# A change to a kernel

A Trainium2 kernel in Tile for eight cores. Each change is traced through the code before it is run; then its result is given, and at the end why.

## The inputs

From the reference program:

~~~python
kernel_name = 'mk_macaron_d1_jaxref_r8_71a774'
~~~

The reference program's inputs, by name, type and shape, before any split over the cores:

~~~text
L0_attn_x: bfloat16 [2, 2048, 256]
L0_attn_conv_w: bfloat16 [3, 256, 192]
L0_attn_conv_b: bfloat16 [192]
L0_attn_wq: bfloat16 [64, 8, 64]
L0_attn_bq: bfloat16 [8, 64]
L0_attn_wk: bfloat16 [64, 8, 64]
L0_attn_bk: bfloat16 [8, 64]
L0_attn_wv: bfloat16 [64, 8, 64]
L0_attn_bv: bfloat16 [8, 64]
L0_attn_wo: bfloat16 [8, 64, 64]
L0_attn_bo: bfloat16 [64]
L0_attn_proj_w: bfloat16 [64, 256]
L0_attn_proj_b: bfloat16 [256]
L0_ffn_gate_up_proj: bfloat16 [8, 352, 256]
L0_ffn_down_proj: bfloat16 [8, 256, 176]
L0_ffn_router_w: bfloat16 [8, 256]
~~~

## The kernel

This version passes the check below. Lines that stand in the diff are not repeated here, as marked.

~~~python
import numpy as np
import concourse.bass as bass
import concourse.tile as tile
from concourse import mybir
BF = mybir.dt.bfloat16
FH = mybir.dt.float16
F32 = mybir.dt.float32
ACTF = mybir.ActivationFunctionType
ALU = mybir.AluOpType
AX = mybir.AxisListType
GROUPS = [list(range(8))]
def input_shard_spec():
    return {"L0_attn_x": ("core_a", ("core_b", "hbm"), None)}
def kernel(tc, ins, outs):
    nc = tc.nc
    V, S, G, T, DS = nc.vector, nc.scalar, nc.gpsimd, nc.tensor, nc.sync
    ins = {k: v[tuple(slice(None) for _ in v.shape)] for k, v in ins.items()}
    x = ins["L0_attn_x"]
    out = outs[0][:, :, :]
    with tc.sbuf_pool(name="const", bufs=1) as cp, \
            tc.sbuf_pool(name="work", bufs=2) as wp, \
# ... lines 22 to 52 stand in the diff
        pbn = cp.tile([1, 256], BF, name="pbn")
        with nc.allow_non_contiguous_dma(reason="small bias columns"):
            DS.dma_start(out=bqv[:, 0, :], in_=ins["L0_attn_bq"].rearrange("h k -> (h k)").rearrange("(c p) -> p c", p=128))
            DS.dma_start(out=bqv[:, 1, :], in_=ins["L0_attn_bv"].rearrange("h k -> (h k)").rearrange("(c p) -> p c", p=128))
            cbs = ins["L0_attn_conv_b"]
            DS.dma_start(out=cb[0:64, 0:1], in_=cbs[64:128].unsqueeze(1))
            DS.dma_start(out=cb[64:128, 0:1], in_=cbs[64:128].unsqueeze(1))
            DS.dma_start(out=cb[0:64, 1:2], in_=cbs[0:64].unsqueeze(1))
            DS.dma_start(out=cb[64:128, 1:2], in_=cbs[128:192].unsqueeze(1))
            DS.dma_start(out=bo[:], in_=ins["L0_attn_bo"].unsqueeze(1))
            DS.dma_start(out=pbn[:], in_=ins["L0_attn_proj_b"].unsqueeze(0))
        pid = DS.partition_id()
        selt = np.zeros((8, 8), np.float32)
        for r in range(8):
            if r % 4:
                selt[r, r - 1] = 1.0
# ... lines 69 to 157 stand in the diff
                V.max(out=m8[:, t, :], in_=lg[:, t, :])
            df = wp.tile([128, n], F32, tag="df" + tag, name="df")
            V.tensor_tensor(out=df[:], in0=m8[:, :, 0], in1=m8[:, :, 1], op=ALU.subtract)
            th = wp.tile([128, n], F32, tag="th" + tag, name="th")
            S.activation(out=th[:], in_=df[:], func=ACTF.Tanh, scale=0.5)
            hi = wp.tile([128, n], F32, tag="hi" + tag, name="hi")
            V.tensor_scalar(out=hi[:], in0=th[:], scalar1=0.5, scalar2=None, op0=ALU.mult)
            lo = wp.tile([128, n], F32, tag="lo" + tag, name="lo")
            V.tensor_scalar(out=lo[:], in0=th[:], scalar1=-0.25, scalar2=0.25, op0=ALU.mult, op1=ALU.add)
            bc = lambda a: a.unsqueeze(2).broadcast_to([128, n, 8])
            g1 = wp.tile([128, n, 8], F32, tag="g1" + tag, name="g1")
            V.tensor_tensor(out=g1[:], in0=lg[:], in1=bc(m8[:, :, 0]), op=ALU.is_ge)
            g2 = wp.tile([128, n, 8], F32, tag="g2" + tag, name="g2")
            V.tensor_tensor(out=g2[:], in0=lg[:], in1=bc(m8[:, :, 1]), op=ALU.is_ge)
            V.tensor_tensor(out=g1[:], in0=g1[:], in1=bc(hi[:]), op=ALU.mult)
            V.tensor_tensor(out=g1[:], in0=g1[:], in1=bc(lo[:]), op=ALU.add)
            cwt = wp.tile([128, n, 8], FH, tag="cwt" + tag, name="cwt")
            V.tensor_tensor(out=cwt[:], in0=g1[:], in1=g2[:], op=ALU.mult)
            pt = ps([8, n, 128], FH, "t", 2)
            for t in range(n):
                T.transpose(pt[:, t, :], cwt[:, t, :], idh[:])
            cT = wp.tile([8, n * 128], FH, tag="cT" + tag, name="cT")
            V.tensor_copy(out=cT[:], in_=pt[:].rearrange("e t p -> e (t p)"))
            px = ps([128, n * 128], F32, "t", 2)
            T.matmul(px[:], lhsT=selT[:].rearrange("e a b -> e (a b)"), rhs=cT[:], start=True, stop=True)
# ... lines 183 to 415 stand in the diff
~~~

## The check

Each version is built for the chip and then run in the instruction-level simulator with its race detector on. The run must end, and the outputs must be finite and agree with the reference within bounds. A version can fail by a data race, a semaphore race, a deadlock, NaN or inf, wrong values, a read of memory that it has not written, or a refusal by the build. The simulator fills memory that was never written with NaN and refuses most reads of bytes that still belong to an earlier tile. Tile gives a tile its slot at its first write; tiles of one tag take their slots in the order in which the code first writes them, while other ready work may be reordered; a deadlock over slots is found when the kernel is built.

## Change 1, to the kernel above

~~~diff
--- before.py
+++ after.py
@@ -22,31 +22,55 @@
             tc.psum_pool(name="ps", bufs=1) as pp:
         def ps(shape, dt, tag, bufs):
             return pp.tile(shape, dt, tag=tag, bufs=bufs, name="ps_" + tag)
-        xs = cp.tile([128, 4, 256], BF, name="xs")
-        DS.dma_start(out=xs[:], in_=x.rearrange("a (t p) d -> p (a t) d", p=128))
+        wz = cp.tile([128, 512], BF, name="wz")
+        V.memset(wz[:], 0.0)
+        def ident(dt, name):
+            t = cp.tile([128, 128], dt, name=name)
+            G.memset(t[:], 0.0)
+            G.affine_select(out=t[:], in_=t[:], compare_op=ALU.not_equal, fill=1.0, base=0,
+                            pattern=[[-1, 128]], channel_multiplier=1)
+            return t
+        idb = ident(BF, "idb")
+        idh = ident(FH, "idh")
+        mh = cp.tile([128, 2], F32, name="mh")
+        V.memset(mh[:], -0.5)
+        xv = x.rearrange("a (t p) d -> p (a t) d", p=128)
+        xs = [None] * 4
+        xh = []
+        for half in (1, 0):
+            t = cp.tile([128, 2, 256], BF, name="xs%d" % half)
+            (DS if half else S).dma_start(out=t[:], in_=xv[:, half * 2:half * 2 + 2, :])
+            xs[half * 2], xs[half * 2 + 1] = t[:, 0, :], t[:, 1, :]
+        gsrc = ins["L0_ffn_gate_up_proj"].rearrange("e r d -> (e r d)").rearrange("(s p f) -> p s f", s=2, p=128)
+        wn = []
+        JC = [(0, 3), (3, 6), (6, 9), (9, 11)]
+        def load_wn(c):
+            a, b = JC[c]
+            t = cp.tile([128, 2, (b - a) * 256], BF, name="wn%d" % c)
+            (DS, S)[c % 2].dma_start(out=t[:], in_=gsrc[:, :, a * 256:b * 256])
+            wn.append(t)
+        load_wn(0)
         rwn = cp.tile([8, 256], BF, name="rwn")
         S.dma_start(out=rwn[:], in_=ins["L0_ffn_router_w"])
-        wn = cp.tile([128, 2, 11 * 256], BF, name="wn")
-        gsrc = ins["L0_ffn_gate_up_proj"].rearrange("e r d -> (e r d)").rearrange("(s p f) -> p s f", s=2, p=128)
-        for s in range(2):
-            for c in range(2):
-                lo, hi = (0, 6 * 256) if c == 0 else (6 * 256, 11 * 256)
-                (DS if s == 0 else S).dma_start(out=wn[:, s, lo:hi], in_=gsrc[:, s, lo:hi])
-        dn = cp.tile([128, 2, 8, 176], BF, name="dn")
+        load_wn(1)
+        wqkv = cp.tile([64, 3, 512], BF, name="wqkv")
+        won = cp.tile([128, 4, 64], BF, name="won")
+        pw = cp.tile([64, 256], BF, name="pw")
+        for i, n in enumerate(("wq", "wk", "wv")):
+            DS.dma_start(out=wqkv[:, i, :], in_=ins["L0_attn_" + n].rearrange("d h k -> d (h k)"))
+        load_wn(2)
+        load_wn(3)
+        S.dma_start(out=won[:], in_=ins["L0_attn_wo"].rearrange("h k o -> (h k) o").rearrange("(c p) o -> p c o", p=128))
+        S.dma_start(out=pw[:], in_=ins["L0_attn_proj_w"])
+        dn = []
         for dt in range(2):
-            DS.dma_start(out=dn[:, dt, :, :],
-                         in_=ins["L0_ffn_down_proj"][:, dt * 128:(dt + 1) * 128, :].rearrange("e p h -> p e h"))
+            t = cp.tile([128, 8, 176], BF, name="dn%d" % dt)
+            DS.dma_start(out=t[:], in_=ins["L0_ffn_down_proj"][:, dt * 128:(dt + 1) * 128, :].rearrange("e p h -> p e h"))
+            dn.append(t[:].rearrange("p e h -> p (e h)"))
         cw = cp.tile([128, 3, 2, 192], BF, name="cw")
         for t in range(3):
             DS.dma_start(out=cw[:, t, :, :],
                          in_=ins["L0_attn_conv_w"][t, :, :].rearrange("(k p) c -> p k c", p=128))
-        wqkv = cp.tile([64, 3, 512], BF, name="wqkv")
-        for i, n in enumerate(("wq", "wk", "wv")):
-            DS.dma_start(out=wqkv[:, i, :], in_=ins["L0_attn_" + n].rearrange("d h k -> d (h k)"))
-        won = cp.tile([128, 4, 64], BF, name="won")
-        DS.dma_start(out=won[:], in_=ins["L0_attn_wo"].rearrange("h k o -> (h k) o").rearrange("(c p) o -> p c o", p=128))
-        pw = cp.tile([64, 256], BF, name="pw")
-        DS.dma_start(out=pw[:], in_=ins["L0_attn_proj_w"])
         bqv = cp.tile([128, 2, 4], BF, name="bqv")
         cb = cp.tile([128, 2], BF, name="cb")
         bo = cp.tile([64, 1], BF, name="bo")
@@ -69,89 +93,68 @@
         seld = nc.inline_tensor(selt, name="halo_sel")
         hsel = cp.tile([128, 8], F32, name="hsel")
         DS.dma_start(out=hsel[:], in_=seld[bass.ds(pid, 1), :].partition_broadcast(128))
-        def ident(dt, name):
-            t = cp.tile([128, 128], dt, name=name)
-            G.memset(t[:], 0.0)
-            G.affine_select(out=t[:], in_=t[:], compare_op=ALU.not_equal, fill=1.0, base=0,
-                            pattern=[[-1, 128]], channel_multiplier=1)
-            return t
-        idb = ident(BF, "idb")
-        idh = ident(FH, "idh")
-        mh = cp.tile([128, 4], F32, name="mh")
-        V.memset(mh[:], -0.5)
+        pwm = ps([128, 512], F32, "t", 2)
+        for i in range(6):
+            T.matmul(pwm[:], lhsT=wz[:, 0:128], rhs=wz[:], start=True, stop=True)
+        def ln_stats(src, tag):
+            n = len(src)
+            st = wp.tile([128, n, 6], F32, tag="st" + tag, name="st", bufs=3)
+            mv = wp.tile([128, n, 2], F32, tag="mv" + tag, name="mv", bufs=3)
+            for t in range(n):
+                V.bn_stats(out=st[:, t, :], in_=src[t])
+                V.bn_aggr(out=mv[:, t, :], in_=st[:, t, :])
+            ve = wp.tile([128, n], F32, tag="ve" + tag, name="ve", bufs=3)
+            V.tensor_scalar(out=ve[:], in0=mv[:, :, 1], scalar1=1e-5, scalar2=None, op0=ALU.add)
+            rs = wp.tile([128, n], F32, tag="rs" + tag, name="rs", bufs=3)
+            G.tensor_tensor(out=rs[:], in0=ve[:], in1=mh[:, 0:n], op=ALU.pow)
+            return mv, rs
+        def norm(src, mv, rs, t, tag):
+            h = wp.tile([128, 256], FH, tag="h" + tag, name="h", bufs=3)
+            V.tensor_scalar(out=h[:], in0=src, scalar1=mv[:, t, 0:1], scalar2=rs[:, t:t + 1],
+                            op0=ALU.subtract, op1=ALU.mult)
+            return h
+        def transpose_h(h):
+            pt = ps([128, 2, 128], FH, "t", 2)
+            for k in range(2):
+                T.transpose(pt[:, k, :], h[:, k * 128:(k + 1) * 128], idh[:])
+            return pt
+        h1T = [cp.tile([128, 2, 256], FH, name="h1T%d" % i) for i in range(2)]
+        xT = cp.tile([128, 2, 512], BF, name="xT")
+        lnx = [None, None]
+        for half in (1, 0):
+            lnx[half] = ln_stats([xs[half * 2], xs[half * 2 + 1]], "a%d" % half)
+            for c in range(2):
+                pt = transpose_h(norm(xs[half * 2 + c], lnx[half][0], lnx[half][1], c, "a"))
+                S.copy(out=h1T[half][:, :, c * 128:(c + 1) * 128], in_=pt[:])
         selT = cp.tile([8, 8, 16], FH, name="selT")
         G.memset(selT[:], 0.0)
         G.affine_select(out=selT[:], in_=selT[:], compare_op=ALU.not_equal, fill=1.0, base=0,
                         pattern=[[-1, 8], [0, 16]], channel_multiplier=1)
-        mq = cp.tile([128, 128], BF, name="mq")
-        G.memset(mq[:], 0.0)
-        G.affine_select(out=mq[:], in_=mq[:], compare_op=ALU.is_ge, fill=-1e9, base=0,
-                        pattern=[[-1, 128]], channel_multiplier=1)
-        ms = cp.tile([128, 128], BF, name="ms")
-        G.memset(ms[:], 0.0)
-        G.affine_select(out=ms[:], in_=ms[:], compare_op=ALU.is_ge, fill=-1e9, base=0,
-                        pattern=[[1, 128]], channel_multiplier=-1)
-        onez = cp.tile([128, 2, 128], BF, name="onez")
-        G.memset(onez[:], 0.0)
-        G.memset(onez[:, 0, 0:64], 1.0)
-        G.memset(onez[:, 1, 64:128], 1.0)
         onesb = cp.tile([128, 128], BF, name="onesb")
         V.memset(onesb[:], 1.0)
-        kbd = cp.tile([128, 4, 2, 128], FH, name="kbd")
-        G.memset(kbd[:], 0.0)
-        vz = cp.tile([128, 4, 2, 128], FH, name="vz")
-        G.memset(vz[:], 0.0)
-        wqT = cp.tile([128, 4, 128], BF, name="wqT")
-        G.memset(wqT[:], 0.0)
-        wkT = cp.tile([128, 4, 2, 64], BF, name="wkT")
-        G.memset(wkT[:], 0.0)
-        wvT = cp.tile([128, 4, 2, 64], BF, name="wvT")
-        G.memset(wvT[:], 0.0)
-        def ln_stats(src, tag):
-            n = src.shape[1]
-            st = wp.tile([128, n, 6], F32, tag="st" + tag, name="st")
-            mv = wp.tile([128, n, 2], F32, tag="mv" + tag, name="mv")
-            for t in range(n):
-                V.bn_stats(out=st[:, t, :], in_=src[:, t, :])
-                V.bn_aggr(out=mv[:, t, :], in_=st[:, t, :])
-            ve = wp.tile([128, n], F32, tag="ve" + tag, name="ve")
-            V.tensor_scalar(out=ve[:], in0=mv[:, :, 1], scalar1=1e-5, scalar2=None, op0=ALU.add)
-            rs = wp.tile([128, n], F32, tag="rs" + tag, name="rs")
-            G.tensor_tensor(out=rs[:], in0=ve[:], in1=mh[:, 0:n], op=ALU.pow)
-            return mv, rs
-        rwT = cp.tile([128, 2, 8], BF, name="rwT")
-        pt = ps([128, 2, 8], BF, "t", 2)
-        for k in range(2):
-            T.transpose(pt[:, k, :], rwn[:, k * 128:(k + 1) * 128], idb[0:8, 0:8])
-        V.tensor_copy(out=rwT[:], in_=pt[:])
-        xT = cp.tile([128, 2, 512], BF, name="xT")
-        for k in range(2):
-            pt = ps([128, 512], BF, "t", 2)
-            for t in range(4):
-                T.transpose(pt[:, t * 128:(t + 1) * 128], xs[:, t, k * 128:(k + 1) * 128], idb[:])
-            S.copy(out=xT[:, k, :], in_=pt[:])
-        wT = cp.tile([128, 11, 2, 2, 128], BF, name="wT")
-        dT = cp.tile([128, 11, 256], BF, name="dT")
+        wT = [cp.tile([128, 2, 2, 128], BF, name="wT%d" % j) for j in range(11)]
+        dT = [cp.tile([128, min(4, 11 - j), 256], BF, name="dT%d" % j) for j in (0, 4, 8)]
         def wt_transpose(j):
             pt = ps([128, 2, 2, 128], BF, "t", 2)
+            w = wn[j // 3]
+            o = (j % 3) * 256
             for k in range(2):
                 for s in range(2):
-                    T.transpose(pt[:, k, s, :], wn[:, s, j * 256 + k * 128:j * 256 + (k + 1) * 128], idb[:])
+                    T.transpose(pt[:, k, s, :], w[:, s, o + k * 128:o + (k + 1) * 128], idb[:])
             src = pt[:].rearrange("p k s (e g q) -> p g (k s e) q", g=2, q=16)
-            dst = wT[:, j, :, :, :].rearrange("p g k (e q) -> p g (k e) q", q=16)
+            dst = wT[j][:].rearrange("p g k (e q) -> p g (k e) q", q=16)
             if j % 2:
                 S.copy(out=dst, in_=src)
             else:
                 V.tensor_copy(out=dst, in_=src)
-        def dn_transpose(j0, n):
+        def dn_transpose(i):
+            n = min(4, 11 - i * 4)
             pt = ps([128, n, 2, 128], BF, "t", 2)
             for jj in range(n):
                 for dt in range(2):
-                    src = dn[:, dt, :, :].rearrange("p e h -> p (e h)")
-                    T.transpose(pt[:, jj, dt, :], src[:, bass.DynSlice(j0 + jj, 128, 11)], idb[:])
-            (S.copy if j0 % 8 else V.tensor_copy)(
-                out=dT[:, j0:j0 + n, :].rearrange("p j d -> p (j d)"),
-                in_=pt[:].rearrange("p j t d -> p (j t d)"))
+                    T.transpose(pt[:, jj, dt, :], dn[dt][:, bass.DynSlice(i * 4 + jj, 128, 11)], idb[:])
+            (S.copy if i % 2 else V.tensor_copy)(
+                out=dT[i][:].rearrange("p j d -> p (j d)"), in_=pt[:].rearrange("p j t d -> p (j t d)"))
         def router(lg, n, tag):
             m8 = wp.tile([128, n, 8], F32, tag="m8" + tag, name="m8")
             for t in range(n):
@@ -183,233 +186,267 @@
             cwx = wp.tile([128, n * 128], FH, tag="cwx" + tag, name="cwx")
             S.copy(out=cwx[:], in_=px[:])
             return cwx
-        def ffn(hT, cwx, tag):
-            act = wp.tile([128, 11, 256], FH, tag="act", name="act")
+        def gate_up(hT, cwx, tag, before=None, after=None):
+            act = [wp.tile([128, min(2, 11 - j0), 256], FH, tag="act%d" % j0, name="act") for j0 in range(0, 11, 2)]
+            silus = []
             for j0 in range(0, 11, 2):
+                if before is not None:
+                    before(j0)
                 n = min(2, 11 - j0)
                 pg = ps([128, n, 256], F32, "g", 2)
                 pu = ps([128, n, 256], F32, "u", 2)
                 for pt, g in ((pg, 0), (pu, 1)):
                     for jj in range(n):
                         for k in range(2):
-                            T.matmul(pt[:, jj, :], lhsT=wT[:, j0 + jj, g, k, :], rhs=hT[:, k, :],
+                            T.matmul(pt[:, jj, :], lhsT=wT[j0 + jj][:, g, k, :], rhs=hT[:, k, :],
                                      start=(k == 0), stop=(k == 1))
                 sg = wp.tile([128, 2, 256], FH, tag="sg", name="sg", bufs=3)
-                S.activation(out=sg[:, 0:n, :], in_=pg[:], func=ACTF.Silu)
-                su = wp.tile([128, 2, 256], FH, tag="su", name="su", bufs=3)
+                silus.append(S.activation(out=sg[:, 0:n, :], in_=pg[:], func=ACTF.Silu))
+                su = wp.tile([128, 2, 256], FH, tag="su", name="su", bufs=4)
                 V.tensor_tensor(out=su[:, 0:n, :], in0=sg[:, 0:n, :], in1=pu[:], op=ALU.mult)
                 cb_ = cwx.unsqueeze(1).broadcast_to([128, n, 256])
-                G.tensor_tensor(out=act[:, j0:j0 + n, :], in0=su[:, 0:n, :], in1=cb_, op=ALU.mult)
-            return act
+                (G if j0 in (0, 4, 6) else V).tensor_tensor(out=act[j0 // 2][:], in0=su[:, 0:n, :], in1=cb_, op=ALU.mult)
+            return act, silus
         def down(act, c):
             pd = ps([128, 256], F32, "d", 2)
             for j in range(11):
-                T.matmul(pd[:], lhsT=act[:, j, c * 128:(c + 1) * 128], rhs=dT[:, j, :],
+                T.matmul(pd[:], lhsT=act[j // 2][:, j % 2, c * 128:(c + 1) * 128], rhs=dT[j // 4][:, j % 4, :],
                          start=(j == 0), stop=(j == 10))
             return pd
-        def transpose_h(h, hT, blk, c0):
-            pt = ps([128, 2, 128], FH, "t", 2)
+        rwT = cp.tile([128, 2, 8], BF, name="rwT")
+        def first_router():
+            pt = ps([128, 2, 8], BF, "t", 2)
             for k in range(2):
-                T.transpose(pt[:, k, :], h[:, k * 128:(k + 1) * 128], idh[:])
-            S.copy(out=hT[:, :, c0:c0 + 128], in_=pt[:])
-        def norm(src, mv, rs, t, tag):
-            h = wp.tile([128, 256], FH, tag="h" + tag, name="h", bufs=3)
-            V.tensor_scalar(out=h[:], in0=src, scalar1=mv[:, t, 0:1], scalar2=rs[:, t:t + 1],
-                            op0=ALU.subtract, op1=ALU.mult)
-            return h
-        mv1, rs1 = ln_stats(xs[:], "a")
-        h1T = cp.tile([128, 2, 512], FH, name="h1T")
-        for t in range(4):
-            transpose_h(norm(xs[:, t, :], mv1, rs1, t, "a"), h1T, t, t * 128)
-        pl = ps([128, 5, 8], F32, "t", 2)
-        for k in range(2):
-            T.matmul(pl[:, 4, :], lhsT=onesb[:], rhs=rwT[:, k, :], start=(k == 0), stop=(k == 1))
-        for t in range(4):
+                T.transpose(pt[:, k, :], rwn[:, k * 128:(k + 1) * 128], idb[0:8, 0:8])
+            V.tensor_copy(out=rwT[:], in_=pt[:])
             for k in range(2):
-                T.matmul(pl[:, t, :], lhsT=xT[:, k, t * 128:(t + 1) * 128], rhs=rwT[:, k, :],
-                         start=(k == 0), stop=(k == 1))
-        csw = cp.tile([128, 8], F32, name="csw")
-        V.tensor_copy(out=csw[:], in_=pl[:, 4, :])
-        lg = wp.tile([128, 4, 8], F32, name="lg")
-        V.tensor_tensor(out=lg[:], in0=mv1[:, :, 0:1].broadcast_to([128, 4, 8]),
-                        in1=csw[:].unsqueeze(1).broadcast_to([128, 4, 8]), op=ALU.mult)
-        V.tensor_tensor(out=lg[:], in0=pl[:, 0:4, :], in1=lg[:], op=ALU.subtract)
-        V.tensor_tensor(out=lg[:], in0=lg[:], in1=rs1[:].unsqueeze(2).broadcast_to([128, 4, 8]), op=ALU.mult)
-        cwx1 = router(lg, 4, "a")
-        for j in range(11):
-            wt_transpose(j)
-        for j0 in range(0, 11, 4):
-            dn_transpose(j0, min(4, 11 - j0))
-        for i, dst in ((0, wqT), (1, wkT), (2, wvT)):
-            pt = ps([128, 4, 64], BF, "t", 2)
-            for c in range(4):
-                T.transpose(pt[:, c, :], wqkv[:, i, c * 128:(c + 1) * 128], idb[0:64, 0:64])
-            if i == 0:
-                V.tensor_copy(out=dst[:, :, 0:64], in_=pt[:])
-            else:
-                V.tensor_copy(out=dst[0:64, :, 0, :], in_=pt[0:64, :, :])
-                V.tensor_copy(out=dst[64:128, :, 1, :], in_=pt[64:128, :, :])
-        pt = ps([64, 4, 128], BF, "t", 2)
-        for c in range(4):
-            T.transpose(pt[:, c, :], won[:, c, :], idb[:])
-        woT = cp.tile([64, 4, 128], BF, name="woT")
-        V.tensor_copy(out=woT[:], in_=pt[:])
+                pt = ps([128, 512], BF, "t", 2)
+                for t in range(4):
+                    T.transpose(pt[:, t * 128:(t + 1) * 128], xs[t][:, k * 128:(k + 1) * 128], idb[:])
+                S.copy(out=xT[:, k, :], in_=pt[:])
+            pl = ps([128, 5, 8], F32, "t", 2)
+            for k in range(2):
+                T.matmul(pl[:, 4, :], lhsT=onesb[:], rhs=rwT[:, k, :], start=(k == 0), stop=(k == 1))
+            for t in range(4):
+                for k in range(2):
+                    T.matmul(pl[:, t, :], lhsT=xT[:, k, t * 128:(t + 1) * 128], rhs=rwT[:, k, :],
+                             start=(k == 0), stop=(k == 1))
+            csw = cp.tile([128, 8], F32, name="csw")
+            V.tensor_copy(out=csw[:], in_=pl[:, 4, :])
+            lg = wp.tile([128, 4, 8], F32, name="lg")
+            for hh in range(2):
+                sl = slice(hh * 2, hh * 2 + 2)
+                mv, rs = lnx[hh]
+                V.tensor_tensor(out=lg[:, sl, :], in0=mv[:, :, 0:1].broadcast_to([128, 2, 8]),
+                                in1=csw[:].unsqueeze(1).broadcast_to([128, 2, 8]), op=ALU.mult)
+                V.tensor_tensor(out=lg[:, sl, :], in0=pl[:, sl, :], in1=lg[:, sl, :], op=ALU.subtract)
+                V.tensor_tensor(out=lg[:, sl, :], in0=lg[:, sl, :], in1=rs[:].unsqueeze(2).broadcast_to([128, 2, 8]), op=ALU.mult)
+            return router(lg, 4, "a")
+        wqT = cp.tile([128, 4, 128], BF, name="wqT")
+        wkT = cp.tile([128, 4, 2, 64], BF, name="wkT")
+        wvT = cp.tile([128, 4, 2, 64], BF, name="wvT")
         am = cp.tile([128, 4, 128], FH, name="am")
-        pa = ps([128, 4, 128], F32, "t", 2)
-        for c in range(4):
-            T.matmul(pa[:, c, :], lhsT=wqT[:, c, :], rhs=wkT[:, c, :, :].rearrange("p a b -> p (a b)"),
-                     start=True, stop=True)
-        S.activation(out=am[:], in_=pa[:], func=ACTF.Copy, scale=0.125)
         ub = cp.tile([128, 4], F32, name="ub")
-        pu_ = ps([128, 4], F32, "t", 2)
-        for c in range(4):
-            T.matmul(pu_[:, c:c + 1], lhsT=wkT[:, c, :, :].rearrange("p a b -> p (a b)"), rhs=bqv[:, 0, c:c + 1],
-                     start=True, stop=True)
-        V.tensor_scalar(out=ub[:], in0=pu_[:], scalar1=0.125, scalar2=None, op0=ALU.mult)
         wop = cp.tile([128, 4, 256], FH, name="wop")
         bm = cp.tile([128, 4, 256], FH, name="bm")
-        for hh in range(2):
-            pt = ps([128, 2, 256], F32, "t", 2)
-            for c in range(2):
-                T.matmul(pt[:, c, :], lhsT=woT[:, hh * 2 + c, :], rhs=pw[:], start=True, stop=True)
-            S.copy(out=wop[:, hh * 2:hh * 2 + 2, :], in_=pt[:])
-        for hh in range(2):
-            pt = ps([128, 2, 256], F32, "t", 2)
-            for c in range(2):
-                T.matmul(pt[:, c, :], lhsT=wvT[:, hh * 2 + c, :, :].rearrange("p a b -> p (a b)"),
-                         rhs=wop[:, hh * 2 + c, :], start=True, stop=True)
-            S.copy(out=bm[:, hh * 2:hh * 2 + 2, :], in_=pt[:])
-        pc = ps([128, 256], F32, "t", 2)
-        for c in range(4):
-            T.matmul(pc[:], lhsT=bqv[:, 1, c:c + 1].broadcast_to([128, 128]), rhs=wop[:, c, :],
-                     start=(c == 0), stop=False)
-        T.matmul(pc[:], lhsT=bo[:].broadcast_to([64, 128]), rhs=pw[:], start=False, stop=False)
-        T.matmul(pc[:], lhsT=onesb[0:1, :], rhs=pbn[:], start=False, stop=True)
         cst = cp.tile([128, 256], F32, name="cst")
-        V.tensor_copy(out=cst[:], in_=pc[:])
         cbf = cp.tile([128, 2], F32, name="cbf")
-        V.tensor_copy(out=cbf[:], in_=cb[:])
         cwa = cp.tile([128, 3, 2, 2, 2, 64], BF, name="cwa")
-        G.tensor_copy(out=cwa[:, :, :, 0, 0, :], in_=cw[:, :, :, 64:128])
-        G.tensor_copy(out=cwa[:, :, :, 0, 1, :], in_=cw[:, :, :, 64:128])
-        G.tensor_copy(out=cwa[:, :, :, 1, 0, :], in_=cw[:, :, :, 0:64])
-        G.tensor_copy(out=cwa[:, :, :, 1, 1, :], in_=cw[:, :, :, 128:192])
-        x1 = cp.tile([128, 4, 256], F32, name="x1")
-        xr = cp.tile([128, 4, 256], F32, name="xr")
-        x2 = cp.tile([128, 4, 256], F32, name="x2")
-        h2T = cp.tile([128, 2, 514], FH, name="h2T")
-        h3T = cp.tile([128, 2, 512], FH, name="h3T")
-        def ffn1_half(half):
-            a = ffn(h1T[:, :, half * 256:(half + 1) * 256], cwx1[:, half * 256:(half + 1) * 256], "a")
+        kbd = [cp.tile([128, 2, 128], FH, name="kbd%d" % b) for b in range(4)]
+        vb = [cp.tile([128, 65], FH, name="vb%d" % b) for b in range(4)]
+        mq = cp.tile([128, 128], BF, name="mq")
+        ms = cp.tile([128, 128], BF, name="ms")
+        def attn_consts():
+            for t in (wqT, wkT, wvT):
+                G.memset(t[:], 0.0)
+            for b in range(4):
+                G.memset(kbd[b][:], 0.0)
+                G.memset(vb[b][:, 64:65], 1.0)
+            G.memset(mq[:], 0.0)
+            G.affine_select(out=mq[:], in_=mq[:], compare_op=ALU.is_ge, fill=-1e9, base=0,
+                            pattern=[[-1, 128]], channel_multiplier=1)
+            G.memset(ms[:], 0.0)
+            G.affine_select(out=ms[:], in_=ms[:], compare_op=ALU.is_ge, fill=-1e9, base=0,
+                            pattern=[[1, 128]], channel_multiplier=-1)
+        def attn_fold():
+            for i, dst in ((0, wqT), (1, wkT), (2, wvT)):
+                pt = ps([128, 4, 64], BF, "t", 2)
+                for c in range(4):
+                    T.transpose(pt[:, c, :], wqkv[:, i, c * 128:(c + 1) * 128], idb[0:64, 0:64])
+                if i == 0:
+                    V.tensor_copy(out=dst[:, :, 0:64], in_=pt[:])
+                else:
+                    V.tensor_copy(out=dst[0:64, :, 0, :], in_=pt[0:64, :, :])
+                    V.tensor_copy(out=dst[64:128, :, 1, :], in_=pt[64:128, :, :])
+            pt = ps([64, 4, 128], BF, "t", 2)
+            for c in range(4):
+                T.transpose(pt[:, c, :], won[:, c, :], idb[:])
+            woT = cp.tile([64, 4, 128], BF, name="woT")
+            S.copy(out=woT[:], in_=pt[:])
+            pa = ps([128, 4, 128], F32, "t", 2)
+            for c in range(4):
+                T.matmul(pa[:, c, :], lhsT=wqT[:, c, :], rhs=wkT[:, c, :, :].rearrange("p a b -> p (a b)"),
+                         start=True, stop=True)
+            S.activation(out=am[:], in_=pa[:], func=ACTF.Copy, scale=0.125)
+            for hh in range(2):
+                pt = ps([128, 2, 256], F32, "t", 2)
+                for c in range(2):
+                    T.matmul(pt[:, c, :], lhsT=woT[:, hh * 2 + c, :], rhs=pw[:], start=True, stop=True)
+                S.copy(out=wop[:, hh * 2:hh * 2 + 2, :], in_=pt[:])
+            for hh in range(2):
+                pt = ps([128, 2, 256], F32, "t", 2)
+                for c in range(2):
+                    T.matmul(pt[:, c, :], lhsT=wvT[:, hh * 2 + c, :, :].rearrange("p a b -> p (a b)"),
+                             rhs=wop[:, hh * 2 + c, :], start=True, stop=True)
+                S.copy(out=bm[:, hh * 2:hh * 2 + 2, :], in_=pt[:])
+        def attn_bias():
+            pu_ = ps([128, 4], F32, "t", 2)
+            for c in range(4):
+                T.matmul(pu_[:, c:c + 1], lhsT=wkT[:, c, :, :].rearrange("p a b -> p (a b)"), rhs=bqv[:, 0, c:c + 1],
+                         start=True, stop=True)
+            V.tensor_scalar(out=ub[:], in0=pu_[:], scalar1=0.125, scalar2=None, op0=ALU.mult)
+            pc = ps([128, 256], F32, "t", 2)
+            for c in range(4):
+                T.matmul(pc[:], lhsT=bqv[:, 1, c:c + 1].broadcast_to([128, 128]), rhs=wop[:, c, :],
+                         start=(c == 0), stop=False)
+            T.matmul(pc[:], lhsT=bo[:].broadcast_to([64, 128]), rhs=pw[:], start=False, stop=False)
+            T.matmul(pc[:], lhsT=onesb[0:1, :], rhs=pbn[:], start=False, stop=True)
+            S.copy(out=cst[:], in_=pc[:])
+            V.tensor_copy(out=cbf[:], in_=cb[:])
+            G.tensor_copy(out=cwa[:, :, :, 0, 0, :], in_=cw[:, :, :, 64:128])
+            G.tensor_copy(out=cwa[:, :, :, 0, 1, :], in_=cw[:, :, :, 64:128])
+            G.tensor_copy(out=cwa[:, :, :, 1, 0, :], in_=cw[:, :, :, 0:64])
+            G.tensor_copy(out=cwa[:, :, :, 1, 1, :], in_=cw[:, :, :, 128:192])
+        x1 = [cp.tile([128, 256], F32, name="x1_%d" % b) for b in range(4)]
+        xr = [cp.tile([128, 256], F32, name="xr_%d" % b) for b in range(4)]
+        x2 = [cp.tile([128, 256], F32, name="x2_%d" % b) for b in range(4)]
+        h2T = [cp.tile([128, 2, 130], FH, name="h2T%d" % b) for b in range(4)]
+        h3T = [cp.tile([128, 2, 256], FH, name="h3T%d" % b) for b in range(2)]
+        ob = [cp.tile([128, 256], BF, name="ob%d" % b) for b in range(4)]
+        hall = cp.tile([128, 8, 4], FH, name="hall")
+        hm = cp.tile([128, 4], FH, name="hm")
+        oall = [cp.tile([128, 8, 256], BF, name="oall%d" % b) for b in range(4)]
+        def ffn1_tail(act, half):
             for c in (1, 0):
                 b = half * 2 + c
-                pd = down(a, c)
-                V.tensor_tensor(out=x1[:, b, :], in0=pd[:], in1=xs[:, b, :], op=ALU.add)
-                G.tensor_tensor(out=xr[:, b, :], in0=x1[:, b, :], in1=cst[:], op=ALU.add)
-                mv, rs = ln_stats(x1[:, b:b + 1, :], "b")
-                transpose_h(norm(x1[:, b, :], mv, rs, 0, "b"), h2T, b, 2 + b * 128)
+                pd = down(act, c)
+                V.tensor_tensor(out=x1[b][:], in0=pd[:], in1=xs[b], op=ALU.add)
+                G.tensor_tensor(out=xr[b][:], in0=x1[b][:], in1=cst[:], op=ALU.add)
+                mv, rs = ln_stats([x1[b][:]], "b")
+                pt = transpose_h(norm(x1[b][:], mv, rs, 0, "b"))
+                S.copy(out=h2T[b][:, :, 2:130], in_=pt[:])
+                if b == 3:
+                    V.tensor_copy(out=hm[:].rearrange("p (k t) -> p k t", k=2), in_=pt[:, :, 126:128])
+                else:
+                    V.tensor_copy(out=h2T[b + 1][:, :, 0:2], in_=pt[:, :, 126:128])
+        exps = []
         def attention(b):
             pk = ps([128, 2, 128], F32, "t", 2)
-            for m in range(2):
+            for m in (1, 0):
                 i = 0
                 for t in range(3):
                     for k in range(2):
                         T.matmul(pk[:, m, :], lhsT=cwa[:, t, k, m, :, :].rearrange("p a b -> p (a b)"),
-                                 rhs=h2T[:, k, b * 128 + t:b * 128 + t + 128], start=(i == 0), stop=(i == 5))
+                                 rhs=h2T[b][:, k, t:t + 128], start=(i == 0), stop=(i == 5))
                         i += 1
+            qv = wp.tile([128, 128], FH, tag="qv", name="qv", bufs=4)
+            V.tensor_scalar(out=qv[:], in0=pk[:, 1, :], scalar1=cbf[:, 1:2], scalar2=None, op0=ALU.add)
             for par in range(2):
                 sl = slice(par * 64, par * 64 + 64)
-                S.activation(out=kbd[sl, b, par, :], in_=pk[sl, 0, :], func=ACTF.Identity, bias=cbf[sl, 0:1])
-            qv = wp.tile([128, 128], FH, tag="qv", name="qv")
-            V.tensor_scalar(out=qv[:], in0=pk[:, 1, :], scalar1=cbf[:, 1:2], scalar2=None, op0=ALU.add)
-            pv = ps([128, 128], FH, "t", 2)
-            T.transpose(pv[:], qv[:], idh[:])
-            V.tensor_copy(out=vz[:, b, 0, 0:64], in_=pv[:, 64:128])
-            V.tensor_copy(out=vz[:, b, 1, 64:128], in_=pv[:, 64:128])
+                S.activation(out=kbd[b][sl, par, :], in_=pk[sl, 0, :], func=ACTF.Identity, bias=cbf[sl, 0:1])
             pq = ps([128, 4, 128], F32, "t", 2)
             for c in range(4):
                 T.matmul(pq[:, c, :], lhsT=am[:, c, :], rhs=qv[:], start=True, stop=True)
-            qt = wp.tile([128, 4, 128], FH, tag="qt", name="qt")
+            qt = wp.tile([128, 4, 128], FH, tag="qt", name="qt", bufs=4)
             V.tensor_tensor(out=qt[:], in0=pq[:], in1=ub[:].unsqueeze(2).broadcast_to([128, 4, 128]), op=ALU.add)
-            mn = wp.tile([128, 4, 2], BF, tag="mn", name="mn")
+            mn = wp.tile([128, 4, 2], FH, tag="mn", name="mn", bufs=4)
             for hh in range(2):
                 p1 = ps([128, 2, 2, 128], F32, "g", 2)
                 T.matmul(p1[:].rearrange("p a b s -> p (a b) s"), lhsT=idb[:], rhs=mq[:].unsqueeze(1).broadcast_to([128, 4, 128]),
                          start=True, stop=False)
                 for c in range(2):
                     T.matmul(p1[:, c, :, :].rearrange("p a s -> p (a s)"), lhsT=qt[:, hh * 2 + c, :],
-                             rhs=kbd[:, b, :, :].rearrange("p a s -> p (a s)"), start=False, stop=(c == 1))
+                             rhs=kbd[b][:].rearrange("p a s -> p (a s)"), start=False, stop=(c == 1))
                 V.tensor_reduce(out=mn[:, hh * 2:hh * 2 + 2, :], in_=p1[:], axis=AX.X, op=ALU.max, negate=True)
-            pr = []
+            pv = ps([128, 128], FH, "t", 2)
+            T.transpose(pv[:], qv[:], idh[:])
+            S.copy(out=vb[b][:, 0:64], in_=pv[:, 64:128])
+            cx = wp.tile([128, 4, 2, 64], FH, tag="cx", name="cx", bufs=4)
             for par in range(2):
                 p2 = ps([128, 4, 128], F32, "u", 2)
-                T.matmul(p2[:], lhsT=kbd[:, b, par, :], rhs=qt[:].rearrange("p c q -> p (c q)"), start=True, stop=False)
-                T.matmul(p2[:], lhsT=idb[:], rhs=ms[:].unsqueeze(1).broadcast_to([128, 4, 128]), start=False, stop=False)
+                T.matmul(p2[:], lhsT=idb[:], rhs=ms[:].unsqueeze(1).broadcast_to([128, 4, 128]), start=True, stop=False)
+                T.matmul(p2[:], lhsT=kbd[b][:, par, :], rhs=qt[:].rearrange("p c q -> p (c q)"), start=False, stop=False)
                 for c in range(4):
-                    T.matmul(p2[:, c, :], lhsT=mn[:, c, par:par + 1].broadcast_to([128, 128]), rhs=idb[:],
+                    T.matmul(p2[:, c, :], lhsT=mn[:, c, par:par + 1].broadcast_to([128, 128]), rhs=idh[:],
                              start=False, stop=(c == 3))
-                pp_ = wp.tile([128, 4, 128], BF, tag="P%d" % par, name="P")
-                S.activation(out=pp_[:], in_=p2[:], func=ACTF.Exp)
-                pr.append(pp_)
-            pden = ps([128, 512], F32, "t", 2)
-            pnum = ps([128, 512], F32, "d", 2)
-            for par in range(2):
-                T.matmul(pden[:], lhsT=onez[:, par, :], rhs=pr[par][:].rearrange("p c q -> p (c q)"),
-                         start=(par == 0), stop=(par == 1))
-            for par in range(2):
-                T.matmul(pnum[:], lhsT=vz[:, b, par, :], rhs=pr[par][:].rearrange("p c q -> p (c q)"),
-                         start=(par == 0), stop=(par == 1))
-            rd = wp.tile([128, 512], F32, tag="rd", name="rd")
-            V.reciprocal(out=rd[:], in_=pden[:])
-            cx = wp.tile([128, 512], FH, tag="cx", name="cx")
-            V.tensor_tensor(out=cx[:], in0=pnum[:], in1=rd[:], op=ALU.mult)
+                pr = wp.tile([128, 4, 128], BF, tag="P%d" % par, name="P", bufs=4)
+                exps.append(S.activation(out=pr[:], in_=p2[:], func=ACTF.Exp))
+                pcx = ps([128, 4, 65], F32, "d", 2)
+                for c in range(4):
+                    T.matmul(pcx[:, c, :], lhsT=pr[:, c, :], rhs=vb[b][:], start=True, stop=True)
+                rd = wp.tile([128, 4], F32, tag="rd", name="rd", bufs=4)
+                V.reciprocal(out=rd[:], in_=pcx[:, :, 64])
+                V.tensor_tensor(out=cx[:, :, par, :], in0=pcx[:, :, 0:64], in1=rd[:].unsqueeze(2).broadcast_to([128, 4, 64]), op=ALU.mult)
+            pt = ps([128, 4, 128], FH, "t", 2)
+            for c in range(4):
+                T.transpose(pt[:, c, :], cx[:, c, :, :].rearrange("p a d -> p (a d)"), idh[:])
+            cxT = wp.tile([128, 4, 128], FH, tag="cxT", name="cxT", bufs=4)
+            S.copy(out=cxT[:], in_=pt[:])
             po = ps([128, 256], F32, "d", 2)
             for c in range(4):
-                T.matmul(po[:], lhsT=cx[:, c * 128:(c + 1) * 128], rhs=bm[:, c, :], start=(c == 0), stop=(c == 3))
-            V.tensor_tensor(out=x2[:, b, :], in0=po[:], in1=xr[:, b, :], op=ALU.add)
-            mv, rs = ln_stats(x2[:, b:b + 1, :], "c")
-            transpose_h(norm(x2[:, b, :], mv, rs, 0, "c"), h3T, b, b * 128)
-        ob = cp.tile([128, 4, 256], BF, name="ob")
-        def ffn2_half(half):
+                T.matmul(po[:], lhsT=cxT[:, c, :], rhs=bm[:, c, :], start=(c == 0), stop=(c == 3))
+            V.tensor_tensor(out=x2[b][:], in0=po[:], in1=xr[b][:], op=ALU.add)
+            mv, rs = ln_stats([x2[b][:]], "c")
+            pt = transpose_h(norm(x2[b][:], mv, rs, 0, "c"))
+            S.copy(out=h3T[b // 2][:, :, (b % 2) * 128:(b % 2) * 128 + 128], in_=pt[:])
+        def router2(half):
             pl2 = ps([128, 2, 8], F32, "t", 2)
             for c in range(2):
-                b = half * 2 + c
                 for k in range(2):
-                    T.matmul(pl2[:, c, :], lhsT=h3T[:, k, b * 128:(b + 1) * 128], rhs=rwT[:, k, :],
+                    T.matmul(pl2[:, c, :], lhsT=h3T[half][:, k, c * 128:(c + 1) * 128], rhs=rwT[:, k, :],
                              start=(k == 0), stop=(k == 1))
             lg2 = wp.tile([128, 2, 8], F32, tag="lg2", name="lg2")
             V.tensor_copy(out=lg2[:], in_=pl2[:])
-            cwx2 = router(lg2, 2, "b")
-            a = ffn(h3T[:, :, half * 256:(half + 1) * 256], cwx2[:], "b")
-            for c in range(2):
-                b = half * 2 + c
-                pd = down(a, c)
-                V.tensor_tensor(out=ob[:, b, :], in0=pd[:], in1=x2[:, b, :], op=ALU.add)
-        ffn1_half(1)
-        hall = cp.tile([128, 8, 4], FH, name="hall")
-        hm = cp.tile([128, 4], FH, name="hm")
-        V.tensor_copy(out=hm[:].rearrange("p (k t) -> p k t", k=2), in_=h2T[:, :, 512:514])
-        with tc.collective(replica_groups=GROUPS, shared_outs=[hall[:]], sems=1) as cc:
-            (r0,) = cc.sems
-            inc = cc.remote_dma_broadcast_einops(hall[:], hm[:], remote_sem=r0, repeat="R p f -> S p R f")
-            cc.wait_inc(r0, inc, acquire=[hall[:]])
-        ffn1_half(0)
-        hw_ = cp.tile([128, 8, 4], F32, name="hw_")
-        V.tensor_tensor(out=hw_[:], in0=hall[:], in1=hsel[:].unsqueeze(2).broadcast_to([128, 8, 4]), op=ALU.mult)
-        with nc.allow_low_precision(reason="one nonzero term"):
-            V.tensor_reduce(out=h2T[:, :, 0:2], in_=hw_[:].rearrange("p r (k t) -> p k t r", k=2), axis=AX.X, op=ALU.add)
-        for b in (3, 2):
-            attention(b)
-        ffn2_half(1)
-        for b in (1, 0):
-            attention(b)
-        ffn2_half(0)
-        oall = cp.tile([128, 8, 1024], BF, name="oall")
-        with tc.collective(replica_groups=GROUPS, shared_outs=[oall[:]], sems=1) as cc:
-            (r1,) = cc.sems
-            inc = cc.remote_dma_broadcast_einops(oall[:], ob[:].rearrange("p t d -> p (t d)"), remote_sem=r1,
-                                                 repeat="R p f -> S p R f")
-            cc.wait_inc(r1, inc, acquire=[oall[:]])
-        of = out.rearrange("a t d -> (a t) d").rearrange("(r b p) d -> p r b d", r=8, p=128)
-        for r in range(8):
-            (DS if r % 2 else S).dma_start(out=of[:, r, :, :], in_=oall[:, r, :].rearrange("p (b d) -> p b d", b=4))
+            return router(lg2, 2, "b")
+        def nosync(after, before, why):
+            tc.add_manual_dep(after.ins, before.ins.name,
+                              mybir.DependencyInfo(mybir.DependencyClass.NoSync, mybir.DependencyReason.DATA), reason=why)
+        of = out.rearrange("a t d -> (a t) d").rearrange("(r b p) d -> p b r d", r=8, p=128)
+        cwx1 = first_router()
+        attn_consts()
+        def weights(j0):
+            for j in range(j0, min(j0 + 2, 11)):
+                wt_transpose(j)
+        act, _ = gate_up(h1T[1], cwx1[:, 256:512], "a", before=weights)
+        for i in range(3):
+            dn_transpose(i)
+        attn_fold()
+        attn_bias()
+        with tc.collective(replica_groups=GROUPS, shared_outs=[hall[:]] + [o[:] for o in oall], sems=5) as cc:
+            ffn1_tail(act, 1)
+            inc = cc.remote_dma_broadcast_einops(hall[:], hm[:], remote_sem=cc.sems[4], repeat="R p f -> S p R f")
+            cc.wait_inc(cc.sems[4], inc, acquire=[hall[:]])
+            act, sil1 = gate_up(h1T[0], cwx1[:, 0:256], "a")
+            ffn1_tail(act, 0)
+            hw_ = cp.tile([128, 8, 4], F32, name="hw_")
+            V.tensor_tensor(out=hw_[:], in0=hall[:], in1=hsel[:].unsqueeze(2).broadcast_to([128, 8, 4]), op=ALU.mult)
+            with nc.allow_low_precision(reason="one nonzero term"):
+                V.tensor_reduce(out=h2T[0][:, :, 0:2], in_=hw_[:].rearrange("p r (k t) -> p k t r", k=2), axis=AX.X, op=ALU.add)
+            for b in (3, 2, 1, 0):
+                attention(b)
+            for e in exps[0:1]:
+                nosync(e, sil1[-1], "exp table after silu")
+            for half in (1, 0):
+                cwx2 = router2(half)
+                act, sil2 = gate_up(h3T[half], cwx2[:], "b")
+                if half:
+                    for e in exps:
+                        nosync(sil2[0], e, "silu table after exp")
+                for c in range(2):
+                    b = half * 2 + c
+                    pd = down(act, c)
+                    V.tensor_tensor(out=ob[b][:], in0=pd[:], in1=x2[b][:], op=ALU.add)
+                    inc = cc.remote_dma_broadcast_einops(oall[b][:], ob[b][:], remote_sem=cc.sems[b],
+                                                         repeat="R p f -> S p R f")
+                    cc.wait_inc(cc.sems[b], inc, acquire=[oall[b][:]])
+                    DS.dma_start(out=of[:, b, :, :], in_=oall[b][:])
~~~

### Trace

1. The diff in order.
- Loads: `xs` becomes two tiles viewed as four APs, `wn` four chunks, `dn` two tiles; some DMAs move to `S`; `wz` is new, `idb`/`idh`/`mh` move up.
- Six warm-up matmuls into `pwm`, tag "t"; LN helpers take lists; `h1T` has two halves.
- `wT`, `dT`, `act`, `kbd`, `x1`, `xr`, `x2`, `h2T`, `h3T`, `ob`, `oall` split into lists; `vz`, `onez` give way to `vb`.
- `gate_up` gains a hook and returns its Silu instructions; `nosync` edges.
- Attention takes its denominator from a 65th column; `mn` becomes FH; `cx` is transposed.
- One collective with five semaphores encloses the tail; the output leaves per block.

2. Weight indices. `JC` is (0,3),(3,6),(6,9),(9,11), and `load_wn` appends in order 0 to 3. `wt_transpose(0)`: wn[0], offset 0. j=5: wn[1], offset 512, end 768 = 3*256. j=10: wn[3], offset 256, end 512 = 2*256. `dn_transpose(2)` has n=3; its last slice starts at 10 and ends at 10+127*11=1407, inside 8*176=1408. `dT[j // 4][:, j % 4, :]` at j=10 is dT[2], row 2 of 3. `act[5][:, 0]` serves j=10, and its tile has min(2,1)=1 row. All in bounds.

3. LN and first router. `mh` shrinks to two columns; is it read wider? `ln_stats` is called with n=2 or n=1, so `mh[:, 0:n]` fits. Half 1 uses blocks 2,3 and half 0 uses 0,1; `lnx[hh]` matches `pl[:, sl, :]`. `mv` and `rs` of "a0" and "a1" are allocated once each, so no rotation overwrites them before the router. `cwx1[:, 256:512]` goes with `h1T[1]`. Matching.

4. PSUM space: tags t, g, u, d with two slots each make eight banks. Largest tiles are 512 fp32, 2 KiB; `pcx` is 4*65*4=1040 bytes. In `first_router`, `pl` stays live until `lg` is formed, and `router` then needs two more "t" tiles in code order; `pl`'s last readers need none of them, so its slot frees. In attention the "t" order is pk, pq, pv, pt, pt; pk is freed by `qv` and `kbd`, pq by `qt`. No reader of an older "t" tile needs a newer one. No slot cycle.

5. Accumulation flags. `pk` now runs m=1 then m=0, each a complete group; the Trainium skill's PSUM page says the first matmul clears written bits, not data, so m=1's finished data stays. `pcx` holds four single-matmul groups, also safe. `p2` opens with the mask over all 512 columns and start=True, then everything accumulates: bits set, adds correct. An allowed key adds to 0, and a masked key lies at -1e9 in either order.

6. Does new attention equal old? `pcx[:, c, :]` uses lhsT `pr[:, c, :]` of [key, query] and rhs `vb[b]` of [key, 65], giving [query, 65]. Column 64 is the sum, since `G.memset(vb[b][:, 64:65], 1.0)` writes it before, and `S.copy(out=vb[b][:, 0:64], in_=pv[:, 64:128])` supplies the values. `cx[q, c, par, d]` transposes to rows par*64+d, the same rows that old `vz` produced for `bm`. `mn` in FH with `idh` keeps both operands of that matmul in one dtype. The numerator takes one PSUM input, with `rd` in SBUF. Legal and equal.

7. Is every `h2T` column written? Reads are `h2T[b][:, k, t:t + 128]`, t up to 2, so 0 to 129. Columns 2:130 come from `S.copy`; columns 0:2 of block b+1 come from `pt[:, :, 126:128]` of block b: b=2 fills 3, b=1 fills 2, b=0 fills 1, and the halo reduce fills 0. Block 3's last two go to `hm`; the old source 512:514 was 2+384+126, the same columns. ScalarE and VectorE both read this `pt` bank; could they collide? Tile orders two engines that touch one bank of a tensor. Closed.

8. GpSimd operands. The split multiplications use `su`, `cb_` and `act`, all SBUF; `kbd`, `vb` and `cwa` are SBUF too. No PSUM operand reaches GpSimd.

9. Pool rotation. `act%d` has two slots and is used by four `gate_up` calls. The third call needs the first's release, which follows `ffn1_tail(act, 1)`, earlier in the code. `sg`, `su`, `P%d` and `qt` rotate with readers that follow directly. `pwm` is overwritten by its own matmuls on one engine and never read. No cycle.

10. Manual edges. `nosync(e, sil1[-1], ...)` passes the later instruction first; if the direction were reversed, exp before silu would close a cycle through x1 and attention. The helper that queues instructions behind another adds its edge to the earlier instruction from the later ones, which is this order. For half=1, `sil2[0]` follows all eight exps; all are earlier in the code and none needs gate_up's tiles. Both ends run on ScalarE, whose queue the skill calls strict FIFO, so an edge without a semaphore suffices. Acyclic.

11. Collective. Each of `cc.sems[0..4]` gets one broadcast and one `wait_inc` of that broadcast's `inc`, so no wait can be met by another's increments. `hm` and `ob[b]` are written once before sending and never afterwards, so a late send cannot read changed bytes. `hall` is read only after `wait_inc(... acquire=[hall[:]])`, `oall[b]` likewise before its `DS.dma_start`. `hall` and the `oall` tiles sit in the const pool with names of their own and have no earlier tenant. Order per core: hm, then b=2,3,0,1, each send ahead of its wait, the same on all cores; no core waits for something a peer sends only after that wait. How the builder treats compute inside a collective is not shown.

12. Output. `of[:, b, :, :]` is [p, r, d], matching `oall[b]` of [128, 8, 256]; row r*512+b*128+p equals the old mapping. Blocks are disjoint.

13. SBUF. Most lists keep the old bytes, `vz` and `onez` disappear, and `wz` adds 1 KiB; growth is small beside the roughly 208 KiB usable per partition.

14. Weighing. No line found leaves bytes unwritten, an index out of range or a wait ambiguous. The riskiest new access is the read of `oall[b]` and `hall` inside one open collective, closed by the separate semaphore and the `acquire` of each `wait_inc`. The remaining doubt is builder rules for that long collective. The forecast is a pass.

Verdict before the run: it passes the check (chance of passing: 75 in 100).

### Result

The version passed the check.

## Why change 1 passed

A near version produced NaN or inf:

~~~text
concourse.bass_interp.WorkerFailure: Worker process crashed during simulation: 1 (exit code 1), 2 (exit code 1), 3 (exit code 1), 4 (exit code 1), 5 (exit code 1), 6 (exit code 1), 7 (exit code 1), 8 (exit code 1)
Worker 1 raised bass_rust.NonfiniteError: dt.float32@ps_u_895_set:[[512, 128], [1, 512]]_acted has 2 nonfinite elements, 0.0030517578125%
(The other workers' errors are in this exception's `raised`, and on stderr.)
~~~

From that version to this one:

~~~diff
--- before.py
+++ after.py
@@ -256,4 +256,5 @@
         vb = [cp.tile([128, 65], FH, name="vb%d" % b) for b in range(4)]
         mq = cp.tile([128, 128], BF, name="mq")
+        ms = cp.tile([128, 128], BF, name="ms")
         def attn_consts():
             for t in (wqT, wkT, wvT):
@@ -265,4 +266,7 @@
             G.affine_select(out=mq[:], in_=mq[:], compare_op=ALU.is_ge, fill=-1e9, base=0,
                             pattern=[[-1, 128]], channel_multiplier=1)
+            G.memset(ms[:], 0.0)
+            G.affine_select(out=ms[:], in_=ms[:], compare_op=ALU.is_ge, fill=-1e9, base=0,
+                            pattern=[[1, 128]], channel_multiplier=-1)
         def attn_fold():
             for i, dst in ((0, wqT), (1, wkT), (2, wvT)):
@@ -371,5 +375,6 @@
             for par in range(2):
                 p2 = ps([128, 4, 128], F32, "u", 2)
-                T.matmul(p2[:], lhsT=kbd[b][:, par, :], rhs=qt[:].rearrange("p c q -> p (c q)"), start=True, stop=False)
+                T.matmul(p2[:], lhsT=idb[:], rhs=ms[:].unsqueeze(1).broadcast_to([128, 4, 128]), start=True, stop=False)
+                T.matmul(p2[:], lhsT=kbd[b][:, par, :], rhs=qt[:].rearrange("p c q -> p (c q)"), start=False, stop=False)
                 for c in range(4):
                     T.matmul(p2[:, c, :], lhsT=mn[:, c, par:par + 1].broadcast_to([128, 128]), rhs=idh[:],
@@ -377,6 +382,4 @@
                 pr = wp.tile([128, 4, 128], BF, tag="P%d" % par, name="P", bufs=4)
                 exps.append(S.activation(out=pr[:], in_=p2[:], func=ACTF.Exp))
-                G.affine_select(out=pr[:], in_=pr[:], compare_op=ALU.is_ge, fill=0.0, base=0,
-                                pattern=[[0, 4], [1, 128]], channel_multiplier=-1)
                 pcx = ps([128, 4, 65], F32, "d", 2)
                 for c in range(4):
~~~

The easiest place to break is the second score product, `p2`. Its shift `mn` comes from `p1`, whose maximum is taken after `mq` puts -1e9 on later keys, so it bounds only the allowed keys. A masked key may score far above it. `p2` therefore needs its own mask before the exponential, and it has one: the matmul of `idb` with `ms`, `start=True`, followed by `kbd` and `mn` accumulating. Exp then sees about -1e9 for masked pairs and gives 0; allowed pairs stay at or below roughly 0.

The near version dropped `ms`, exponentiated the raw difference, and zeroed masked entries afterwards with `G.affine_select` on `pr`. The message names the activated `ps_u_895_set`, shape [128, 512], with 2 nonfinite elements; 2 of 65536 is the printed 0.0030517578125%. `pu` also carries tag "u", but Silu reads `pg`, of tag "g"; of the printed "u" tiles only `p2` is activated, so Exp is the instruction. The message does not give their positions, but the diff does settle what they are: `ms` adds 0 to every allowed pair, so those sums are the same in the version that passed, and a masked sum that was already NaN or +inf would have stayed so under -1e9. The two elements are therefore masked pairs with a finite sum whose exponential overflowed. The check stops at the activation, before the select could overwrite them.

The rule comes from the code: shift by a masked maximum, so mask before Exp. The kernel before the change also added `ms` in `p2`, after `kbd`; only the order moved.

On a chip. No chip run of this version is shown, and a pass in the simulator leaves that open.

The trace in hindsight. The forecast was right. Step 5 decided it: "`p2` opens with the mask over all 512 columns and start=True, then everything accumulates". It did not say that `mn` bounds only allowed keys, so that without the mask Exp can overflow; the risk was closed without being named. The pass settles step 11's doubt, compute inside one long collective, as far as the build and simulator go; the space estimate of step 13 is settled the same way.

To carry over. When a change moves or reorders a softmax mask, check that the maximum subtracted covers every element that reaches Exp, or that the mask is added before Exp; zeroing afterwards comes too late for an overflow.
